# A change to a kernel

A Trainium2 kernel in raw Bass. Each change is traced through the code before it is run; then its result is given, and at the end why.

## The inputs

The reference program's inputs, by name, type and shape:

~~~text
L0_attn_a_x: float32 [4, 512, 256]
L0_attn_a_wq: float32 [256, 256]
L0_attn_a_bq: float32 [256]
L0_attn_a_wk: float32 [256, 64]
L0_attn_a_bk: float32 [64]
L0_attn_a_wv: float32 [256, 64]
L0_attn_a_bv: float32 [64]
L0_attn_a_wo: float32 [256, 256]
L0_attn_a_bo: float32 [256]
L0_attn_a_q_norm_scale: float32 [16]
L0_attn_a_k_norm_scale: float32 [16]
L0_attn_b_Wq: float32 [256, 256]
L0_attn_b_Wk: float32 [256, 256]
L0_attn_b_Wv: float32 [256, 256]
L0_attn_b_Wo: float32 [256, 256]
L0_attn_b_bank_weights: float32 [16, 4]
L0_attn_b_memories: float32 [4, 16, 16, 16]
L0_attn_b_memory_norms: float32 [4, 16, 16]
L0_ffn_Wr: float32 [256, 8]
L0_ffn_Wg: float32 [8, 256, 176]
L0_ffn_Wu: float32 [8, 256, 176]
L0_ffn_Wd: float32 [8, 176, 256]
~~~

## The kernel

This version passes the check below. Parts that the changes do not touch are left out, as marked.

~~~python
from contextlib import ExitStack
import numpy as np
import concourse.bass as bass
from concourse import mybir
ALU = mybir.AluOpType
ACT = mybir.ActivationFunctionType
AX = mybir.AxisListType
F32 = mybir.dt.float32
F16 = mybir.dt.float16
BF16 = mybir.dt.bfloat16
U32 = mybir.dt.uint32
I32 = mybir.dt.int32
P = 128
B, S, D = 4, 512, 256
NT = S // P
KC = D // P
NH, NG, HD = 16, 4, 16
REP = NH // NG
# ... lines 19 to 22 left out
NE, FI = 8, 176
# ... lines 24 to 27 left out
LN_EPS, RMS_EPS, MEM_EPS = 1e-5, 1e-6, 1e-6
MASKED = -1e30
# ... lines 30 to 41 stand in the diff
YS_ROWS = 2 * B * S + FILLERS * P
ROW = D + 2
# ... lines 44 to 50 stand in the diff
LAG = 2
NPR = 6
OUTPUT_BANKS = (5, 6)
class Work:
    HOP = 0.2
    def __init__(self):
        self.steps = {}
    def add(self, engine, rank, time, kind, *a, after=(), behind=(), lands=0.0, banks=(), emptied=None):
        self.steps[engine, kind, *a] = (rank, time, tuple(after), tuple(behind), lands, banks, emptied)
    def order(self):
# ... lines 61 to 69 left out
        while ready:
# ... lines 71 to 97 left out
            for u in users[s]:
                needs[u] -= 1
                if not needs[u]:
                    ready[u] = max([ends[p] + (self.HOP if p[0] != u[0] else 0.0) for p in self.steps[u][2]]
# ... lines 102 to 108 stand in the diff
    return iter([lo + (hi - lo) * (k + 0.5) / n for k in range(n)])
PE, ACTE, DVE, POOL, SP = "PE", "ACT", "DVE", "POOL", "SP"
F_BANKS, S_BANKS, M_BANKS, TAIL_BANKS = (0, 1, 2), (3, 4), (7,), (7, 5, 6)
def front(w, b, ranks):
# ... lines 113 to 119 stand in the diff
    for i in range(NT):
        w.add(ACTE, r(), 0.6, "f_apply", b, i, after=[(DVE, "f_scale", b)] + [(PE, "f_turn", b - 1)] * (b > 0)
              + [(ACTE, "f_apply", b, i - 1)] * (i > 0))
    w.add(PE, r(), 0.5, "f_turn", b, after=[(ACTE, "f_apply", b, NT - 1), (DVE, "constants")],
# ... lines 124 to 130 stand in the diff
    made = [(ACTE, "qkv", b, NT - 1)]
    w.add(POOL, r(), 3.8, "cosines", b, after=made + [(POOL, "constants")] + [(DVE, "queries", b - 1)] * (b > 0))
    w.add(DVE, r(), 2.0, "cosines", b, after=made + [(POOL, "constants")] + [(DVE, "queries", b - 1)] * (b > 0))
    w.add(ACTE, r(), 1.3, "square", b, after=made + [(DVE, "mean_square", b - 1)] * (b > 0))
    w.add(DVE, r(), 1.8, "mean_square", b, after=[(ACTE, "square", b)])
# ... lines 136 to 143 stand in the diff
          + [(SP, "place_keys", b - 2, g) for g in range(NG) if b >= 2])
    for g in range(NG):
# ... lines 146 to 152 stand in the diff
              banks=m, emptied=(ACTE, "queriesT", b, n))
# ... lines 154 to 178 left out
        last = NG * b + g - 2
# ... lines 180 to 200 left out
def norm(w, s, b, ranks, banks):
    r = lambda: next(ranks)
    last = before(s, b)
    for n in range(2):
        src = ([(DVE, "project", b, n)], [(DVE, "join", 0, b, n) if (0, b) in JOINED else (POOL, "add", 0, b, 1)],
               [(DVE, "mem_out", b, 2 * n), (DVE, "mem_out", b, 2 * n + 1)])[s]
        w.add(DVE, r(), 1.3, "stats", s, b, n, after=src + ([(POOL, "pow", *last), (DVE, "scale", *last)] if last else []))
    w.add(POOL, r(), 1.1, "pow", s, b, after=[(DVE, "stats", s, b, n) for n in range(2)]
          + ([(ACTE, "apply", *last, NT - 1)] if last else []))
    w.add(DVE, r(), 0.2, "scale", s, b, after=[(POOL, "pow", s, b)] + ([(ACTE, "apply", *last, NT - 1)] if last else []))
    if s == 1:
        old = [(PE, "turn", 1, b - 1, kc) for kc in range(KC) if b]
    else:
        old = [(POOL, "scatter", s // 2, b - 2, i, k) for i in range(NT) for k in range(2)] if b >= 2 else []
        if s == 2 and b < 2:
            old = [(POOL, "scatter", 0, b + 2, i, k) for i in range(NT) for k in range(2)]
    for i in range(NT):
        w.add(ACTE, r(), 0.6, "apply", s, b, i, after=[(DVE, "scale", s, b)] + old
              + [(ACTE, "apply", s, b, i - 1)] * (i > 0))
    if s != 1:
        w.add(SP, r(), 0.5, "copy", s, b, after=[(ACTE, "apply", s, b, NT - 1)], lands=2.5)
    for kc in range(KC):
        w.add(PE, r(), 0.55, "turn", s, b, kc, after=[(ACTE, "apply", s, b, NT - 1)], behind=[(PE, "turn", s, b, 0)] * kc, banks=banks,
              emptied=(ACTE, "turn", s, b, kc))
        w.add(ACTE, r(), 0.6, "turn", s, b, kc, after=[(PE, "turn", s, b, kc)]
              + ([(PE, "mq", b - 1, mc) for mc in range(KC) if b] if s == 1 else
                 [(PE, "router", last[0] // 2, last[1])] if last else []))
def route(w, f, b, ranks, banks):
    r = lambda: next(ranks)
    last = (f, b - 1) if b else (0, B - 1) if f else None
    prior = [(DVE, "place", *last), (DVE, "weigh", *last)] if last else []
    w.add(PE, r(), 1.9, "router", f, b, after=[(ACTE, "turn", 2 * f, b, kc) for kc in range(KC)], banks=banks,
# ... lines 233 to 239 stand in the diff
    for k in range(2):
        for i in range(NT):
# ... lines 242 to 260 stand in the diff
    w.add(SP, t(-4), 0.45, "load", f, j, after=src + used, behind=follow(SP, "load"), lands=2.3)
# ... lines 262 to 268 stand in the diff
    w.add(DVE, t(0), 0.75, "gate_up", f, j, after=[(ACTE, "gate_up", f, j)]
          + ([(PE, "hidden", f, j - 2)] if j >= 2 else []))
    w.add(PE, t(1), 0.25, "hidden", f, j, after=[(DVE, "gate_up", f, j)] + follow(PE, "hidden"), banks=banks["H"],
          emptied=(ACTE, "hidden", f, j))
    w.add(ACTE, t(1), 0.4, "hidden", f, j, after=[(PE, "hidden", f, j)] + ([(PE, "down", f, j - 2)] if j >= 2 else []))
    w.add(PE, t(2), 0.88, "down", f, j, after=[(ACTE, "hidden", f, j)] + follow(PE, "down"), banks=banks["Y"],
          emptied=(DVE, "down", f, j))
    w.add(DVE, t(2), 0.5, "down", f, j, after=[(PE, "down", f, j)]
          + ([(POOL, "down", *tile_before(f, j, NYO))] if j >= NYO or f else [(DVE, "banks")]))
    w.add(POOL, t(2), 1.25, "down", f, j, after=[(DVE, "down", f, j)], behind=follow(POOL, "down"), lands=2.5)
def tile_before(f, j, n):
    return (f, j - n) if j >= n else (f - 1, max(range(j % n, TILES, n)))
def combine(w, f, b, rank):
    done = tiles_with(b)
    rows = [(POOL, "down", f, j) for j in range(done - NYO, done)]
# ... lines 284 to 292 stand in the diff
def memory(w, b, lo, mid, hi):
# ... lines 294 to 309 left out
    for i in range(NT):
# ... lines 311 to 320 left out
        w.add(PE, times[i + 1], 0.6, "combT", b, i, after=[(POOL, "main", b, i, kc) for kc in range(KC)], banks=(3, 4),
              emptied=(ACTE, "combT", b, i))
        w.add(ACTE, times[i + 1], 0.4, "combT", b, i, after=[(PE, "combT", b, i)]
              + ([(PE, "mem_out", *divmod(t, NT))] if t >= 0 else []))
        w.add(PE, times[i + 2], 0.9, "mem_out", b, i, after=[(ACTE, "combT", b, i)], banks=(3, 4),
              emptied=(DVE, "mem_out", b, i))
        w.add(DVE, times[i + 2], 0.45, "mem_out", b, i, after=[(PE, "mem_out", b, i)])
UNIT, TURN = 1.25, 32.0
# ... lines 329 to 381 stand in the diff
              "turns": (2, NT, HD), "wo": (KC, D), "bo": (D,)}
LATE_PACK = {"wr": (KC, NE), "iota": (NE,), "base": (NE,), "before": (P,), "steps": (16,), "upto": (SEGS, SEGS),
             "tiles": (JL,), "next_expert": (SEGS,), "ids": (B, NT, 2), "pad_ids": (FILLERS,), "mwq": (KC, D), "mwo": (KC, D), "mem": (KC, NB * P), "mnorm": (KC, NB * HP),
             "bank": (KC, NB, HP)}
def width(pack):
    return sum(int(np.prod(shape)) for shape in pack.values())
def build(nc, x, first_pack, late_pack, norm_sums, experts, out):
# ... lines 389 to 391 left out
    ys = [nc.dram_tensor(f"ys{f}", (YS_ROWS, D), F32, kind="Internal").ap() for f in range(2)]
    with ExitStack() as ctx:
        def sb(name, shape, dt=F32):
            return ctx.enter_context(nc.sbuf_tensor(name, shape, dt))
        sems = []
        def sem(name):
            sems.append(ctx.enter_context(nc.semaphore(name)))
            return sems[-1]
# ... lines 400 to 410 left out
        first, late = views(first_rows[:], FIRST_PACK), views(late_rows[:], LATE_PACK)
# ... lines 412 to 447 left out
        kbd = sb("kbd", [P, NG, REP, S], F16)
# ... lines 449 to 471 left out
        part = sb("part", [P, B, NE], BF16)
# ... lines 473 to 476 left out
        pl_cmp = sb("pl_cmp", [P, NE, 16])
        pl_sum = sb("pl_sum", [P, SEGS, SEGS])
        pl_mask = sb("pl_mask", [P, JL, SEGS])
        pl_prod = sb("pl_prod", [P, JL, SEGS])
        pl_base = sb("pl_base", [P, JL])
# ... lines 482 to 487 stand in the diff
        th = sb("th", [P, 2, FI])
# ... lines 489 to 493 left out
        xm = rota[:].rearrange("p i h d -> p (i h d)")[:, 0:NT * D].rearrange("p (i c) -> p i c", i=NT)
        xmT = rotb[:].rearrange("p i h d -> p (i h d)")[:, 0:KC * S].rearrange("p (k s) -> p k s", k=KC)
# ... lines 496 to 503 stand in the diff
            .rearrange("p (u n c) -> p u n c", u=4, n=NB)
# ... lines 505 to 508 left out
        filled, taken = [sem(f"filled{n}") for n in range(8)], [sem(f"taken{n}") for n in range(8)]
        first_loaded, late_loaded, experts_loaded = sem("first_loaded"), sem("late_loaded"), sem("experts_loaded")
# ... lines 511 to 513 left out
        scales_ready, rope_ready, presets = sem("scales_ready"), sem("rope_ready"), sem("presets")
# ... lines 515 to 521 left out
        shift_ready, prob_used, o_ready = sem("shift_ready"), sem("prob_used"), sem("o_ready")
        var_ready, rstd_ready = [sem(f"var_ready{s}") for s in range(2)], [sem(f"rstd_ready{s}") for s in range(2)]
        nb_ready, n_ready = [sem(f"nb_ready{s}") for s in range(2)], [sem(f"n_ready{s}") for s in range(2)]
        gap_ready, e2_ready, chosen_ready = sem("gap_ready"), sem("e2_ready"), sem("chosen_ready")
        pos_ready = sem("pos_ready")
        scattered = [sem(f"scattered{n}") for n in range(2)]
        padded = sem("padded")
# ... lines 529 to 535 stand in the diff
        summed = sem("summed")
        stored = sem("stored")
        dve_step, pool_step = sem("dve_step"), sem("pool_step")
        def counted(eng, signal):
            count = [0]
            def link(ins):
                count[0] += 1
                ins.then_inc(signal, 1)
                eng.wait_ge(signal, count[0])
# ... lines 545 to 550 left out
        def made(eng, *step):
            bank, n = PLACE[step]
            eng.wait_ge(filled[bank], n)
            return bank
        def out_of(eng, *step):
            bank, n = PLACE[step]
            eng.wait_ge(taken[bank], n)
        def norms(s, b):
            return (b + 1) if s < 2 else B + b + 1
        def routes(f, b):
# ... lines 561 to 568 stand in the diff
        def combined(eng, f, b, halves=2):
            if (f, b) in JOINED:
                eng.wait_ge(joined, 2 * JOINED.index((f, b)) + halves)
            else:
                eng.wait_ge(added[b], 16 * 2 * sum((g, b) not in JOINED for g in range(f + 1)))
        with nc.Block() as block:
            @block.sync
            def _(sp):
# ... lines 577 to 580 left out
                def filler(n):
# ... lines 582 to 590 stand in the diff
                        sp.dma_start(norms_all, norm_sums).then_inc(norms_loaded, 16)
                        for e in range(0, NE, 2):
                            sp.dma_start(wexp[:, e:e + 2], experts[:, e:e + 2]).then_inc(experts_loaded, 16)
                    elif kind == "spare":
                        sp.wait_ge(zeros_ready, 1)
# ... lines 596 to 609 left out
                    elif kind == "copy":
                        s, b = a
                        sp.wait_ge(n_ready[0], norms(s, b))
# ... lines 613 to 631 stand in the diff
                                xrow[f, j + k] = v
                        if j >= NXIN:
                            wait_for_row(sp, f, j - NXIN)
                        elif f:
                            wait_for_row(sp, 0, max(range(j % NXIN, TILES, NXIN)))
                        sp.dma_start(xin[:, j % NXIN], xs[f][bass.ds(xrow[f, j], P)]).then_inc(xin_loaded[j % NXIN], 16)
                    elif kind == "fetch":
                        f, b, k = a
# ... lines 640 to 649 stand in the diff
                        sp.dma_start(out_v[b], xall[:, b * NT:(b + 1) * NT]).then_inc(stored, 16)
                sp.wait_ge(stored, 16 * B)
            @block.tensor
            def _(pe):
# ... lines 654 to 656 left out
                for kind, *a in ORDER[PE]:
# ... lines 658 to 795 left out
                    elif kind == "rank":
# ... lines 797 to 808 left out
                                           start=False, stop=True, skip_group_check=True)
# ... lines 810 to 816 stand in the diff
                            mm = pe.matmul(PS[:, bank, 0:NE], ones_b[:], part[:, c], start=(c == 0),
                                           stop=(c == batches - 1))
                        mm.then_inc(filled[bank], 1)
                    elif kind == "xT":
# ... lines 821 to 825 left out
                                              ident_f)
# ... lines 827 to 836 stand in the diff
                            for k, v in enumerate(nc.values_load_multi_w_load_instructions(
# ... lines 838 to 1056 left out
            def _(dve):
                link = counted(dve, dve_step)
                def statistics(t, h, stat, mv, veps):
                    for i in range(2):
                        last = dve.bn_stats(stat[:, 2 * h + i], xall[:, t + i])
                    link(last)
                    for i in range(2):
                        last = dve.bn_aggr(mv[:, 2 * h + i], stat[:, 2 * h + i])
                    link(last)
                    return dve.tensor_scalar(veps[:, 2 * h:2 * h + 2], mv[:, 2 * h:2 * h + 2, 1], LN_EPS, None, ALU.add)
# ... lines 1067 to 1075 stand in the diff
                                          ALU.mult).then_inc(scales_ready, 1)
                        dve.tensor_copy(ident_b[:], ident_f)
                        dve.tensor_copy(mask_b[:], first["mask"]).then_inc(masks_ready, 1)
# ... lines 1079 to 1219 left out
                    elif kind == "place":
                        f, b = a
                        bank = made(dve, "rank", f, b)
                        dve.tensor_tensor(slot[:], PS[:, bank, 0:NT * NE].rearrange("p (i e) -> p i e", i=NT),
                                          late["base"].unsqueeze(1).to_broadcast([P, NT, NE]), ALU.add)\
                           .then_inc(taken[bank], 1)
                        out_of(dve, "rank", f, b)
                        link(dve.tensor_tensor(slots[:], ceq[:], slot[:].unsqueeze(2).to_broadcast([P, NT, 2, NE]),
                                               ALU.mult))
# ... lines 1229 to 1296 stand in the diff
                        dve.tensor_tensor(bankw[:], late["bank"],
                                          bmax[:].unsqueeze(2).to_broadcast([P, KC, NB, HP]),
                                          ALU.subtract).then_inc(bank_shifted, 1)
# ... lines 1300 to 1347 left out
                    elif kind == "main":
# ... lines 1349 to 1353 left out
                        dve.tensor_tensor(
                            scl[:, u % 4].rearrange("p n (h d) -> p (n h) d", h=HP),
                            PS[:, bank].rearrange("p (n d) -> p n d", d=MD),
                            wgt[:, b % 2, i, kc].unsqueeze(2).to_broadcast([P, NB * HP, MD]), ALU.mult)\
# ... lines 1358 to 1367 stand in the diff
                        t = b * NT + i
                        dve.tensor_tensor(xall[:, t], xall[:, t], PS[:, bank, 0:D], ALU.add).then_inc(taken[bank], 1)
            @block.gpsimd
# ... lines 1371 to 1377 stand in the diff
                        link(pool.memset(ka[:].bitcast(U32), 0))
                        pool.memset(ka[:, :, :, HD:HD + 2], SHIFT)
# ... lines 1380 to 1385 stand in the diff
                            for q in range(2):
                                last = pool.tensor_tensor(
                                    rope[:, n, q], first["turns"][:, n],
                                    first["nscale"][:, n, q].unsqueeze(1).to_broadcast([P, NT, HD]), ALU.mult)
                        last.then_inc(rope_ready, 1)
# ... lines 1391 to 1421 left out
                        pool.tensor_copy(before_b[:], late["before"]).then_inc(before_ready, 1)
# ... lines 1423 to 1471 left out
    rows = lambda a, *shape: f(np.broadcast_to(a, (P, *shape)))
# ... lines 1473 to 1490 left out
    bank = g["L0_attn_b_bank_weights"]
# ... lines 1492 to 1507 left out
        "upto": rows(P * (seg[None, :] <= seg[:, None]), SEGS, SEGS), "tiles": rows(P * np.arange(JL), JL),
# ... lines 1509 to 1523 left out
~~~

## The check

Each version is built for the chip and then run in the instruction-level simulator with its race detector on. The run must end, and the outputs must be finite and agree with the reference within bounds. A version can fail by a data race, a semaphore race, a deadlock, NaN or inf, wrong values, a read of memory that it has not written, or a refusal by the build. The simulator fills memory that was never written with NaN and refuses most reads of bytes that still belong to an earlier tile.

## Change 1, to the kernel above

~~~diff
--- before.py
+++ after.py
@@ -30,12 +30,19 @@
 ATT_SCALE = HD ** -0.5
 REGION = B * S + P
 TILES = 2 * B * S // P + NE - 1
-BEFORE = 2 * (B - 1) * S
-EARLY = (BEFORE - NE * (P - 1) + P - 1) // P
-MIXED = BEFORE // P + NE - 1
-LATER = TILES - EARLY
-JE, JL = -(-EARLY // 4) * 4, -(-LATER // 4) * 4
+def full_tiles(batches):
+    return -(-(2 * batches * S - NE * (P - 1)) // P)
+STAGES = [(2, 0, full_tiles(2)), (3, full_tiles(2), full_tiles(3)), (B, full_tiles(3), TILES)]
+LAST = len(STAGES) - 1
+MIXED = 2 * (B - 1) * S // P + NE - 1
 SEGS = 2 * NE
+PLAN_N = [-(-(hi - lo) // 4) * 4 for _, lo, hi in STAGES]
+PLAN_E = [2 * sum(PLAN_N[:n]) for n in range(LAST + 1)]
+PLAN_R = [e + n for e, n in zip(PLAN_E, PLAN_N)]
+PLAN_PADS = 2 * sum(PLAN_N)
+JL = max(PLAN_N)
+def stage_of(j):
+    return next(n for n, (_, _, hi) in enumerate(STAGES) if j < hi)
 SPARE = NE
 XS_ROWS = NE * REGION + SPARE * P
 FILLERS = NE + SPARE
@@ -44,7 +51,6 @@
 WROW = 2 * 2 * FI + 2 * D
 DOWN = 2 * 2 * FI
 NXIN, NYO, NXT = 8, 4, 3
-PLAN_E, PLAN_R, PLAN_PADS = (0, 2 * JE), (JE, 2 * JE + JL), 2 * (JE + JL)
 UNITS = [(i, r, n) for i, n in ((3, 1), (2, 1), (1, 2), (0, 4)) for r in range(0, REP, n)]
 NU = len(UNITS)
 BU = NG * NU
@@ -102,7 +108,7 @@
                                    + [issued[p] for p in self.steps[u][3]])
         assert len(ends) == len(self.steps), sorted(set(self.steps) - set(ends))[:20]
         return orders, places
-JOINED = [(0, 0), (1, B - 1)]
+JOINED = [(0, 0)] + [(1, b) for b in range(B)]
 def tiles_with(b):
     return MIXED if b < B - 1 else TILES
 def spread(lo, hi, n):
@@ -113,7 +119,7 @@
     r = lambda: next(ranks)
     m = F_BANKS + M_BANKS if b == 0 else M_BANKS
     for h in range(2):
-        w.add(DVE, r(), 1.3, "f_stats", b, h, after=[(SP, "constants")] + [(POOL, "f_pow", b - 1)] * (b > 0))
+        w.add(DVE, r(), 1.3, "f_stats", b, h, after=[(SP, "load_x")] + ([(POOL, "f_pow", b - 1), (DVE, "queries", 0)] if b else []))
     w.add(POOL, r(), 1.1, "f_pow", b, after=[(DVE, "f_stats", b, 0), (DVE, "f_stats", b, 1)]
           + [(ACTE, "f_apply", b - 1, NT - 1)] * (b > 0))
     w.add(DVE, r(), 0.2, "f_scale", b, after=[(POOL, "f_pow", b)] + [(ACTE, "f_apply", b - 1, NT - 1)] * (b > 0))
@@ -124,7 +130,7 @@
           banks=m, emptied=(ACTE, "f_turn", b))
     w.add(ACTE, r(), 1.05, "f_turn", b, after=[(PE, "f_turn", b)] + [(PE, "qkv", b - 1, NT - 1)] * (b > 0))
     for i in range(NT):
-        w.add(PE, r(), 0.5, "qkv", b, i, after=[(ACTE, "f_turn", b), (ACTE, "constants"), (POOL, "constants")]
+        w.add(PE, r(), 0.5, "qkv", b, i, after=[(ACTE, "f_turn", b), (ACTE, "constants"), (POOL, "presets")]
               + [(PE, "qkv", b, i - 1)] * (i > 0), banks=m, emptied=(ACTE, "qkv", b, i))
         w.add(ACTE, r(), 0.66, "qkv", b, i, after=[(PE, "qkv", b, i)] + [(ACTE, "qkv", b, i - 1)] * (i > 0)
               + [(POOL, "cosines", b - 1), (DVE, "queries", b - 1)] * (b > 0 and i == 0))
@@ -136,8 +142,8 @@
     w.add(ACTE, r(), 3.2, "inv_rms", b, after=[(DVE, "mean_square", b)] + [(DVE, "queries", b - 1)] * (b > 0))
     w.add(DVE, r(), 1.5, "rotate", b, after=[(POOL, "cosines", b), (DVE, "cosines", b)])
     old = [(PE, "shiftedT", b - 2, NG - 1)] if b >= 2 else []
-    w.add(POOL, r(), 0.3, "clear", b, after=old + [(POOL, "constants"), (DVE, "constants")])
-    w.add(DVE, r(), 0.45, "keys", b, after=[(ACTE, "inv_rms", b), (DVE, "rotate", b), (POOL, "constants")]
+    w.add(POOL, r(), 0.3, "clear", b, after=old + [(POOL, "presets"), (DVE, "presets")])
+    w.add(DVE, r(), 0.45, "keys", b, after=[(ACTE, "inv_rms", b), (DVE, "rotate", b), (POOL, "presets")]
           + [(PE, "keysT", b - 1)] * (b > 0))
     w.add(PE, r(), 0.25, "keysT", b, after=[(DVE, "keys", b)], banks=m, emptied=(ACTE, "keysT", b))
     w.add(ACTE, r(), 0.6, "keysT", b, after=[(PE, "keysT", b)]
@@ -146,7 +152,7 @@
         w.add(SP, r(), 1.8, "place_keys", b, g, after=[(ACTE, "keysT", b)] + [(PE, "second", b - 1, g, NU - 1)] * (b > 0),
               behind=[(SP, "place_keys", b, g - 1)] * (g > 0), lands=1.8)
     w.add(DVE, r(), 1.25, "queries", b, after=[(ACTE, "inv_rms", b), (DVE, "rotate", b), (DVE, "keys", b),
-                                               (DVE, "constants")] + old)
+                                               (DVE, "presets")] + old)
     for n in range(2):
         w.add(PE, r(), 0.45, "queriesT", b, n, after=[(DVE, "queries", b), (POOL, "clear", b)],
               behind=[(PE, "queriesT", b, 0)] * n,
@@ -233,7 +239,7 @@
           emptied=(DVE, "top2", f, b))
     w.add(DVE, r(), 2.4, "top2", f, b, after=[(PE, "router", f, b)] + prior)
     w.add(ACTE, r(), 0.25, "choose", f, b, after=[(DVE, "top2", f, b)])
-    w.add(DVE, r(), 0.9, "choose", f, b, after=[(DVE, "top2", f, b)])
+    w.add(DVE, r(), 0.9, "choose", f, b, after=[(DVE, "top2", f, b), (SP, "load_late")])
     w.add(PE, r(), 0.5, "rank", f, b, after=[(DVE, "choose", f, b)], banks=banks, emptied=(DVE, "place", f, b))
     w.add(DVE, r(), 0.9, "weigh", f, b, after=[(ACTE, "choose", f, b), (DVE, "choose", f, b)])
     w.add(DVE, r(), 1.0, "place", f, b, after=[(PE, "rank", f, b)], behind=[(DVE, "weigh", f, b)])
@@ -242,19 +248,20 @@
             w.add(POOL, r(), 1.25, "scatter", f, b, i, k, after=[(DVE, "place", f, b), (DVE, "weigh", f, b)]
                   + [(SP, "copy", 2 * f, b)] * k, lands=2.5)
 def release(w, f, n, rank, banks):
-    w.add(PE, rank, 0.3, "count", f, n, after=[(DVE, "choose", f, b) for b in range(B - 1 + n)], banks=banks,
-          emptied=(DVE, "plan", f, n))
-    w.add(DVE, rank, 4.0, "plan", f, n, after=[(PE, "count", f, n)]
-          + ([(DVE, "plan", f, 0)] if n else [(DVE, "down", f - 1, TILES - 1)] if f else []))
-    if n:
-        w.add(SP, rank, 4.0, "pads", f, after=[(DVE, "plan", f, 1)], lands=2.5)
+    w.add(PE, rank, 0.3, "count", f, n, after=[(DVE, "choose", f, b) for b in range(STAGES[n][0])], banks=banks,
+          emptied=(DVE, "plan", f, n, 3 if n == 1 else 0))
+    prior = [(DVE, "plan", f, n - 1, 3)] if n else [(DVE, "down", f - 1, TILES - 1)] if f else [(DVE, "presets")]
+    for part, time in enumerate((1.6, 1.7 if n == LAST else 1.2, 1.7 if n == LAST else 1.2, 1.4)[:4 - (n == LAST)]):
+        w.add(DVE, rank, time, "plan", f, n, part, after=[(DVE, "plan", f, n, part - 1)] if part else
+              [(PE, "count", f, n)] + prior)
+    if n == LAST:
+        w.add(SP, rank, 9.0, "pads", f, after=[(DVE, "plan", f, n, 2)], lands=2.5)
 def tile(w, f, j, rank, gap, banks):
     t = lambda k: rank + gap * k
-    early = j < EARLY
-    b0, b1 = (0, B - 1) if early else (B - 1, B)
-    src = [(DVE, "plan", f, 1 - early)] + [(POOL, "scatter", f, b, i, k) for b in range(b0, b1) for i in range(NT)
-                                           for k in range(2)]
-    if not early:
+    n = stage_of(j)
+    src = [(DVE, "plan", f, n, 2)] + [(POOL, "scatter", f, b, i, k) for b in range(STAGES[n][0]) for i in range(NT)
+                                      for k in range(2)]
+    if n == LAST:
         src += [(SP, "pads", f)]
     used = [(POOL, "down", *tile_before(f, j, NXIN))] if j >= NXIN or f else []
     follow = lambda e, kind: [(e, kind, f, j - 1)] if j else []
@@ -262,7 +269,7 @@
     w.add(PE, t(-1), 0.27, "xT", f, j, after=[(SP, "load", f, j)] + follow(PE, "xT"), banks=banks["X"],
           emptied=(ACTE, "xT", f, j))
     w.add(ACTE, t(-1), 0.4, "xT", f, j, after=[(PE, "xT", f, j)] + ([(PE, "gate_up", f, j - NXT)] if j >= NXT else []))
-    w.add(PE, t(0), 1.28, "gate_up", f, j, after=[(ACTE, "xT", f, j), (SP, "constants")] + follow(PE, "gate_up"),
+    w.add(PE, t(0), 1.28, "gate_up", f, j, after=[(ACTE, "xT", f, j), (SP, "load_late")] + follow(PE, "gate_up"),
           banks=banks["G"], emptied=(DVE, "gate_up", f, j))
     w.add(ACTE, t(0), 0.35, "gate_up", f, j, after=[(PE, "gate_up", f, j)]
           + ([(DVE, "gate_up", f, j - 2)] if j >= 2 else []))
@@ -284,9 +291,11 @@
     n = JOINED.index((f, b)) if (f, b) in JOINED else None
     for k in range(2):
         if n is None:
-            w.add(POOL, rank + 0.1 * k, 1.4, "add", f, b, k, after=rows + [(POOL, "add", f, b, 0)] * k, lands=6.0)
+            w.add(POOL, rank + 0.1 * k, 1.4, "add", f, b, k, after=rows + [(POOL, "add", f, b, 0)] * k,
+                  behind=[(POOL, "pow", 1, 0)], lands=8.0)
         else:
-            w.add(SP, rank, 0.5, "fetch", f, b, k, after=rows + [(DVE, "join", *JOINED[n - 1], 1)] * n, lands=3.5)
+            w.add(SP, rank, 0.5, "fetch", f, b, k, after=rows + ([(DVE, "join", *JOINED[n - 2], 1)] if n >= 2 else []),
+                  lands=4.0)
     for h in range(2 * (n is not None)):
         w.add(DVE, rank, 1.4, "join", f, b, h, after=[(SP, "fetch", f, b, k) for k in range(2)],
               behind=[(DVE, "join", f, b, 0)] * h)
@@ -329,53 +338,56 @@
 def plan_work():
     w = Work()
     unit = lambda u: UNIT * u
-    w.add(SP, -999, 4.0, "constants", lands=6.0)
-    w.add(ACTE, -999, 2.6, "constants", after=[(SP, "constants")])
-    w.add(DVE, -999, 1.0, "constants", after=[(SP, "constants")])
-    w.add(POOL, -999, 8.0, "constants", after=[(DVE, "constants")])
-    w.add(POOL, unit(6), 2.0, "late", after=[(SP, "constants"), (POOL, "constants")])
-    w.add(DVE, unit(7), 0.6, "bank_shift", after=[(SP, "constants")])
-    w.add(ACTE, unit(7), 0.3, "banks", after=[(DVE, "bank_shift")])
-    w.add(DVE, unit(8), 3.0, "banks", after=[(ACTE, "banks")])
-    w.add(SP, unit(8), 4.0, "spare", after=[(POOL, "late")])
+    w.add(SP, -999, 0.5, "load_x", lands=4.5)
+    w.add(SP, -998, 0.5, "constants", behind=[(SP, "load_x")], lands=6.0)
+    w.add(SP, -997, 6.5, "load_late", behind=[(SP, "constants")], lands=12.0)
+    w.add(ACTE, -999, 2.4, "constants", after=[(SP, "constants")])
+    w.add(DVE, -999, 3.0, "presets")
+    w.add(DVE, -800, 0.9, "constants", after=[(SP, "constants"), (DVE, "presets")])
+    w.add(POOL, -999, 6.3, "presets")
+    w.add(POOL, -800, 1.2, "constants", after=[(DVE, "constants"), (POOL, "presets")])
+    w.add(POOL, unit(6), 0.6, "late", after=[(SP, "load_late"), (POOL, "constants")])
+    for k, time in enumerate((0.5, 2.6)):
+        w.add(DVE, unit(16), time, ("bank_shift", "banks")[k], after=[((SP, "load_late"), (ACTE, "banks"))[k],
+                                                                      (DVE, "queries", 0)])
+    w.add(ACTE, unit(16), 0.3, "banks", after=[(DVE, "bank_shift")])
+    w.add(SP, unit(8), 8.0, "spare", after=[(POOL, "late"), (SP, "place_keys", 0, NG - 1)])
     tail = unit(BU * B)
     for b in range(B):
         lo = unit(BU * (b - 1) + 2)
         front(w, b, spread(-900, -100, 64) if b == 0 else spread(lo, unit(BU * b - 5), 64))
         scores(w, b, unit)
         t0 = unit(BU * (b + 1) + NU + 1 + LAG)
-        t1 = unit(BU * (b + 1) + 36)
+        t1 = unit(BU * (b + 1) + (26 if b == B - 2 else 36))
         if b == B - 1:
             t0, t1 = tail, tail + 1
         back(w, b, spread(t0, t0 + 0.3 * (t1 - t0), 8))
         m = M_BANKS if b < B - 1 else TAIL_BANKS
         norm(w, 0, b, spread(t0 + 0.3 * (t1 - t0), t0 + 0.7 * (t1 - t0), 16), m)
         route(w, 0, b, spread(t0 + 0.7 * (t1 - t0), t1, 16), m)
-    release(w, 0, 0, tail - 1, M_BANKS)
-    release(w, 0, 1, tail + 2, TAIL_BANKS)
+    release(w, 0, 0, unit(BU * (B - 1) + 8), M_BANKS)
+    release(w, 0, 1, unit(BU * (B - 1) + 28), M_BANKS)
+    release(w, 0, 2, tail + 2, TAIL_BANKS)
     for j in range(TILES):
-        if j < EARLY:
-            tile(w, 0, j, tail + 20 + 3 * j, 3, {"X": (2,), "G": (0, 1), "H": (2,), "Y": (2,)} if j < 7 else
-                 {"X": (2,), "G": (0, 1), "H": (3,), "Y": (4,)})
-        else:
-            late = 8 * max(0, j - MIXED)
-            tile(w, 0, j, tail + 20 + 3 * j + late, 3, {"X": (2,), "G": (0, 1), "H": (3,), "Y": (4,)})
+        rank = tail + 20 + 3 * j + 8 * max(0, j - MIXED)
+        rest = (2, 3, 4) if j < STAGES[LAST][1] else (2, 3, 4, 7)
+        tile(w, 0, j, rank, 3, {"X": rest, "G": (0, 1), "H": rest, "Y": rest})
     start = tail + 20 + 3 * MIXED
     for b in range(B):
         combine(w, 0, b, start - 20 + b)
         t = start + TURN * b
         memory(w, b, t - 18, t, t + TURN)
-        norm(w, 2, b, spread(t + TURN, t + TURN + 8, 16), (7,))
-        route(w, 1, b, spread(t + TURN + 8, t + TURN + 18, 16), (7,))
+        norm(w, 2, b, spread(t + TURN, t + TURN + 6, 16), (7,))
+        route(w, 1, b, spread(t + TURN + 6, t + TURN + 12, 16), (7,))
     last = start + TURN * (B + 1)
-    release(w, 1, 0, start + TURN * B, (7,))
-    release(w, 1, 1, start + TURN * B + 19, (7,))
+    for n, (batches, _, _) in enumerate(STAGES):
+        release(w, 1, n, start + TURN * batches + 13, (7,))
     for j in range(TILES):
-        tile(w, 1, j, last + 3 * j, 3, {"X": (6,), "G": (1, 2), "H": (6,), "Y": (5,)} if j < EARLY else
-             {"X": (3,), "G": (1, 2), "H": (4,), "Y": (5,)})
+        rest = (3, 4, 5, 6) if j < STAGES[LAST][1] else (3, 4, 5, 6, 7)
+        tile(w, 1, j, last + 3 * j, 3, {"X": rest, "G": (1, 2), "H": rest, "Y": rest})
     for b in range(B):
         combine(w, 1, b, last + 2 * TILES + b)
-        w.add(SP, last + 3 * TILES, 0.5, "store", b, after=[(DVE, "join", 1, b, 1) if (1, b) in JOINED else (POOL, "add", 1, b, 1)], lands=4.0)
+        w.add(SP, last + 2 * TILES + b + 0.5, 0.5, "store", b, after=[(DVE, "join", 1, b, 1)], lands=4.0)
     return w
 ORDER, PLACE = plan_work().order()
 FIRST_PACK = {"ident": (P,), "wqkv": (KC, QKV), "bqkv": (QKV,), "mask": (P,), "nscale": (2, 2, HD),
@@ -482,6 +494,7 @@
         pl_tiles, pl_upto = sb("pl_tiles", [P, SEGS]), sb("pl_upto", [P, SEGS])
         pl_lo, pl_hi, pl_skip = sb("pl_lo", [P, SEGS + 1]), sb("pl_hi", [P, SEGS]), sb("pl_skip", [P, SEGS])
         pl_full, pl_all, pl_tmp = sb("pl_full", [P, NE]), sb("pl_all", [P, NE]), sb("pl_tmp", [P, NE])
+        pl_done = sb("pl_done", [P, NE])
         plan = sb("plan", [P, PLAN_PADS + NE], I32)
         xin = sb("xin", [P, NXIN, ROW])
         xTt = sb("xTt", [P, NXT, D])
@@ -496,8 +509,8 @@
         mexp = sq[:].rearrange("p i h d -> p (i h d)")[:, 0:KC * S].rearrange("p (k s) -> p k s", k=KC)
         sig = qT1[:].rearrange("p b g s -> p (b g s)").bitcast(F32)\
             .rearrange("p (b k s) -> p b k s", b=2, k=KC)
-        fetched = kbd[:].rearrange("p g r s -> p (g r s)").bitcast(F32)[:, 0:2 * NT * D]\
-            .rearrange("p (k i c) -> p k i c", k=2, i=NT)
+        fetched = kbd[:].rearrange("p g r s -> p (g r s)").bitcast(F32)\
+            .rearrange("p (n k i c) -> p n k i c", n=2, k=2, i=NT)
         den = sb("den", [P, NT, KC, NB * HP])
         wgt = sb("wgt", [P, 2, NT, KC, NB * HP])
         scl = qa[:].rearrange("p b i h d -> p (b i h d)").bitcast(F32)\
@@ -529,7 +542,8 @@
         xin_loaded = [sem(f"xin_loaded{n}") for n in range(NXIN)]
         tanh_ready = sem("tanh_ready")
         y_stored = [sem(f"y_stored{n}") for n in range(NYO)]
-        added, fetched_rows, joined = [sem(f"added{b}") for b in range(B)], sem("fetched_rows"), sem("joined")
+        added, joined = [sem(f"added{b}") for b in range(B)], sem("joined")
+        fetched_rows = [sem(f"fetched_rows{n}") for n in range(2)]
         plan_ready = sem("plan_ready")
         copied = [sem(f"copied{n}") for n in range(2)]
         neg_ready, mexp_ready = sem("neg_ready"), sem("mexp_ready")
@@ -561,8 +575,6 @@
             return B * f + b + 1
         def scattered_rows(eng, f, b):
             eng.wait_ge(scattered[b % 2], 16 * 2 * NT * ((routes(f, b) + 1) // 2))
-        def tiles_of(n):
-            return range(EARLY) if n == 0 else range(EARLY, TILES)
         def wait_for_row(eng, f, j):
             n = j % NYO
             eng.wait_ge(y_stored[n], 16 * (f * len(range(n, TILES, NYO)) + j // NYO + 1))
@@ -582,9 +594,11 @@
                     return zeros[:, n:n + ROW]
                 xrow = {}
                 for kind, *a in ORDER[SP]:
-                    if kind == "constants":
+                    if kind == "load_x":
                         sp.dma_start(xall[:, 0:NT], x_v[0]).then_inc(x_loaded[0], 16)
+                    elif kind == "constants":
                         sp.dma_start(first_rows[:], first_pack).then_inc(first_loaded, 16)
+                    elif kind == "load_late":
                         for b in range(1, B):
                             sp.dma_start(xall[:, b * NT:(b + 1) * NT], x_v[b]).then_inc(x_loaded[b], 16)
                         sp.dma_start(late_rows[:], late_pack).then_inc(late_loaded, 16)
@@ -613,19 +627,20 @@
                         sp.dma_start(xn[:, b % 2, :, 1, 0:D], xn[:, b % 2, :, 0, 0:D]).then_inc(copied[b % 2], 16)
                     elif kind == "pads":
                         (f,) = a
-                        sp.wait_ge(plan_ready, 2 * f + 2)
+                        sp.wait_ge(plan_ready, (LAST + 1) * (f + 1))
                         for e0 in range(0, NE, 4):
                             for k, v in enumerate(value(PLAN_PADS + e0, XS_ROWS - P)):
                                 sp.dma_start(xs[f][bass.ds(v, P)], filler(e0 + k)).then_inc(padded, 16)
                     elif kind == "load":
                         f, j = a
-                        n = int(j >= EARLY)
-                        i = j - tiles_of(n)[0]
+                        n = stage_of(j)
+                        batches, first_tile, _ = STAGES[n]
+                        i = j - first_tile
                         if i == 0:
-                            sp.wait_ge(plan_ready, 2 * f + n + 1)
-                            for b in range(B - 1 + n):
+                            sp.wait_ge(plan_ready, (LAST + 1) * f + n + 1)
+                            for b in range(batches):
                                 scattered_rows(sp, f, b)
-                            if n:
+                            if n == LAST:
                                 sp.wait_ge(padded, 16 * (2 * SPARE + NE * (f + 1)))
                         if i % 4 == 0:
                             for k, v in enumerate(value(PLAN_R[n] + i, XS_ROWS - P)):
@@ -640,10 +655,10 @@
                         for j in range(tiles_with(b) - NYO, tiles_with(b)):
                             wait_for_row(sp, f, j)
                         n = JOINED.index((f, b))
-                        if n:
-                            sp.wait_ge(joined, 2 * n)
-                        sp.dma_start(fetched[:, k], ys[f][2 * S * b:2 * S * (b + 1)]
-                                     .rearrange("(i p k) c -> k p i c", i=NT, k=2)[k]).then_inc(fetched_rows, 16)
+                        if n >= 2:
+                            sp.wait_ge(joined, 2 * (n - 1))
+                        sp.dma_start(fetched[:, n % 2, k], ys[f][2 * S * b:2 * S * (b + 1)]
+                                     .rearrange("(i p k) c -> k p i c", i=NT, k=2)[k]).then_inc(fetched_rows[n % 2], 16)
                     elif kind == "store":
                         (b,) = a
                         combined(sp, 1, b)
@@ -810,7 +825,7 @@
                         mm.then_inc(filled[bank], 1)
                     elif kind == "count":
                         f, n = a
-                        batches = B - 1 + n
+                        batches = STAGES[n][0]
                         pe.wait_ge(chosen_ready, routes(f, batches - 1))
                         bank = room(pe, kind, f, n)
                         for c in range(batches):
@@ -827,10 +842,10 @@
                         mm.then_inc(filled[bank], 1)
                     elif kind == "gate_up":
                         f, j = a
-                        n = int(j >= EARLY)
-                        i = j - tiles_of(n)[0]
+                        n = stage_of(j)
+                        i = j - STAGES[n][1]
                         if i == 0:
-                            pe.wait_ge(plan_ready, 2 * f + n + 1)
+                            pe.wait_ge(plan_ready, (LAST + 1) * f + n + 1)
                             if j == 0 and f == 0:
                                 pe.wait_ge(experts_loaded, 16 * NE // 2)
                         if i % 4 == 0:
@@ -1067,9 +1082,10 @@
                 def turned(n, q, nh):
                     return rope[:, n, q].unsqueeze(2).to_broadcast([P, NT, nh, HD])
                 for kind, *a in ORDER[DVE]:
-                    if kind == "constants":
+                    if kind == "presets":
                         dve.memset(qa[:].bitcast(U32), 0).then_inc(presets, 1)
                         dve.memset(pl_lo[:, SEGS:], float(NE * REGION))
+                    elif kind == "constants":
                         dve.wait_ge(first_loaded, 16)
                         dve.tensor_copy(ident_h[:], ident_f).then_inc(ident_ready, 1)
                         dve.tensor_scalar(first["nscale"][:, :, 0], first["nscale"][:, :, 0], ATT_SCALE, None,
@@ -1229,68 +1245,91 @@
                         link(dve.tensor_reduce(posf[:], slots[:], AX.X, ALU.add))
                         dve.tensor_copy(pos[:, f, b], posf[:]).then_inc(pos_ready, 1)
                     elif kind == "plan":
-                        f, n = a
+                        f, n, piece = a
                         bank = made(dve, "count", f, n)
                         count = PS[:, bank, 0:NE]
                         steps = late["steps"].unsqueeze(1).to_broadcast([P, NE, 16])
-                        if n == 0 and f:
-                            made(dve, "down", f - 1, TILES - 1)
-                        segs, tiles = (NE, JE) if n == 0 else (SEGS, JL)
+                        segs, tiles = SEGS if n == LAST else NE, PLAN_N[n]
+                        own = (pl_tiles if n == LAST else pl_full)[:, 0:segs]
                         mask, prod = pl_mask[:, 0:tiles, 0:segs], pl_prod[:, 0:tiles, 0:segs]
-                        if n == 0:
+                        if piece == 0 and n < LAST:
+                            if n == 0 and f:
+                                made(dve, "down", f - 1, TILES - 1)
                             link(dve.tensor_scalar(pl_tmp[:], count, float(1 - P), None, ALU.add))
                             link(dve.tensor_tensor(pl_cmp[:], pl_tmp[:].unsqueeze(2).to_broadcast([P, NE, 16]), steps,
                                                    ALU.is_gt))
                             link(dve.tensor_reduce(pl_full[:], pl_cmp[:], AX.X, ALU.add))
-                            own = pl_full
-                            dve.tensor_scalar(pl_skip[:, 0:NE], own[:], -float(P), float(REGION), ALU.mult, ALU.add)
-                        else:
+                            if n:
+                                link(dve.tensor_tensor(pl_full[:], pl_full[:], pl_done[:], ALU.subtract))
+                                dve.scalar_tensor_tensor(pl_skip[:, 0:NE], own, -float(P), pl_hi[:, 0:NE],
+                                                         ALU.mult, ALU.add)
+                            else:
+                                dve.tensor_scalar(pl_skip[:, 0:NE], own, -float(P), float(REGION), ALU.mult, ALU.add)\
+                                   .then_inc(taken[bank], 1)
+                        elif piece == 0:
                             dve.tensor_tensor(plan[:, PLAN_PADS:], count, late["base"], ALU.add)
                             link(dve.tensor_tensor(pl_cmp[:], count.unsqueeze(2).to_broadcast([P, NE, 16]), steps,
                                                    ALU.is_gt))
                             dve.tensor_reduce(pl_tmp[:], pl_cmp[:], AX.X, ALU.add).then_inc(taken[bank], 1)
-                            out_of(dve, "count", f, 1)
+                            out_of(dve, "count", f, n)
                             dve.tensor_tensor(pl_tiles[:, NE:], pl_tmp[:], pl_all[:], ALU.subtract)
                             link(dve.scalar_tensor_tensor(pl_hi[:, NE:], pl_tmp[:], float(P), late["base"],
                                                           ALU.mult, ALU.add))
                             dve.tensor_tensor(pl_skip[:, NE:], pl_lo[:, NE + 1:], pl_hi[:, NE:], ALU.subtract)
-                            own = pl_tiles
-                        link(dve.tensor_tensor(pl_sum[:, 0:segs, 0:segs], own[:].unsqueeze(1).to_broadcast([P, segs, segs]),
-                                               late["upto"][:, 0:segs, 0:segs], ALU.mult))
-                        link(dve.tensor_reduce(pl_upto[:, 0:segs], pl_sum[:, 0:segs, 0:segs], AX.X, ALU.add))
-                        link(dve.tensor_tensor(mask, pl_upto[:, 0:segs].unsqueeze(1).to_broadcast([P, tiles, segs]),
-                                               late["tiles"][:, 0:tiles].unsqueeze(2).to_broadcast([P, tiles, segs]),
-                                               ALU.is_le))
-                        link(dve.tensor_tensor(prod, mask, late["next_expert"][:, 0:segs].unsqueeze(1)
-                                               .to_broadcast([P, tiles, segs]), ALU.mult))
-                        link(dve.tensor_reduce(pl_base[:, 0:tiles], prod, AX.X, ALU.add))
-                        dve.tensor_copy(plan[:, PLAN_E[n]:PLAN_E[n] + tiles], pl_base[:, 0:tiles])
-                        link(dve.tensor_tensor(prod, mask, pl_skip[:, 0:segs].unsqueeze(1)
-                                               .to_broadcast([P, tiles, segs]), ALU.mult))
-                        link(dve.tensor_reduce(pl_base[:, 0:tiles], prod, AX.X, ALU.add))
-                        rows = plan[:, PLAN_R[n]:PLAN_R[n] + tiles]
-                        if n == 0:
-                            dve.tensor_tensor(rows, pl_base[:, 0:tiles], late["tiles"][:, 0:tiles], ALU.add)\
-                               .then_inc(plan_ready, 1)
-                            link(dve.tensor_tensor(pl_cmp[:], count.unsqueeze(2).to_broadcast([P, NE, 16]), steps,
-                                                   ALU.is_gt))
-                            dve.tensor_reduce(pl_all[:], pl_cmp[:], AX.X, ALU.add).then_inc(taken[bank], 1)
-                            link(dve.scalar_tensor_tensor(pl_tmp[:], pl_full[:], -float(P), pl_upto[:, 0:NE],
+                        if piece == 0:
+                            link(dve.tensor_tensor(pl_sum[:, 0:segs, 0:segs], own.unsqueeze(1)
+                                                   .to_broadcast([P, segs, segs]), late["upto"][:, 0:segs, 0:segs],
+                                                   ALU.mult))
+                            link(dve.tensor_reduce(pl_upto[:, 0:segs], pl_sum[:, 0:segs, 0:segs], AX.X, ALU.add))
+                        elif piece == 1:
+                            link(dve.tensor_tensor(mask, pl_upto[:, 0:segs].unsqueeze(1).to_broadcast([P, tiles, segs]),
+                                                   late["tiles"][:, 0:tiles].unsqueeze(2)
+                                                   .to_broadcast([P, tiles, segs]), ALU.is_le))
+                            link(dve.tensor_tensor(prod, mask, late["next_expert"][:, 0:segs].unsqueeze(1)
+                                                   .to_broadcast([P, tiles, segs]), ALU.mult))
+                            link(dve.tensor_reduce(pl_base[:, 0:tiles], prod, AX.X, ALU.add))
+                            link(dve.tensor_copy(plan[:, PLAN_E[n]:PLAN_E[n] + tiles], pl_base[:, 0:tiles]))
+                        elif piece == 2:
+                            link(dve.tensor_tensor(prod, mask, pl_skip[:, 0:segs].unsqueeze(1)
+                                                   .to_broadcast([P, tiles, segs]), ALU.mult))
+                            link(dve.tensor_reduce(pl_base[:, 0:tiles], prod, AX.X, ALU.add))
+                            rows = plan[:, PLAN_R[n]:PLAN_R[n] + tiles]
+                            if n == 0:
+                                dve.tensor_tensor(rows, pl_base[:, 0:tiles], late["tiles"][:, 0:tiles], ALU.add)\
+                                   .then_inc(plan_ready, 1)
+                            else:
+                                link(dve.tensor_tensor(pl_base[:, 0:tiles], pl_base[:, 0:tiles],
+                                                       late["tiles"][:, 0:tiles], ALU.add))
+                                dve.tensor_scalar(rows, pl_base[:, 0:tiles], pl_lo[:, 0:1], None, ALU.add)\
+                                   .then_inc(plan_ready, 1)
+                        else:
+                            if n == 1:
+                                link(dve.tensor_tensor(pl_cmp[:], count.unsqueeze(2).to_broadcast([P, NE, 16]), steps,
+                                                       ALU.is_gt))
+                                dve.tensor_reduce(pl_all[:], pl_cmp[:], AX.X, ALU.add).then_inc(taken[bank], 1)
+                            link(dve.scalar_tensor_tensor(pl_tmp[:], own, -float(P), pl_upto[:, 0:NE],
                                                           ALU.mult, ALU.add))
-                            link(dve.tensor_scalar(pl_tmp[:], pl_tmp[:], -1.0 / P, float(EARLY), ALU.mult, ALU.add))
-                            link(dve.scalar_tensor_tensor(pl_tmp[:], pl_tmp[:], 0.0, pl_full[:], ALU.max, ALU.min))
-                            out_of(dve, "count", f, 0)
-                            dve.tensor_tensor(pl_tiles[:, 0:NE], pl_all[:], pl_tmp[:], ALU.subtract)
-                            dve.scalar_tensor_tensor(pl_lo[:, 0:NE], pl_tmp[:], float(P), late["base"], ALU.mult, ALU.add)
-                            dve.scalar_tensor_tensor(pl_lo[:, NE:SEGS], pl_all[:], float(P), late["base"],
-                                                     ALU.mult, ALU.add)
-                            link(dve.scalar_tensor_tensor(pl_hi[:, 0:NE], pl_all[:], float(P), late["base"],
+                            link(dve.tensor_scalar(pl_tmp[:], pl_tmp[:], -1.0 / P, float(STAGES[n][2] - STAGES[n][1]),
+                                                   ALU.mult, ALU.add))
+                            if n == 0:
+                                link(dve.scalar_tensor_tensor(pl_done[:], pl_tmp[:], 0.0, own, ALU.max, ALU.min))
+                            else:
+                                link(dve.scalar_tensor_tensor(pl_tmp[:], pl_tmp[:], 0.0, own, ALU.max, ALU.min))
+                                link(dve.tensor_tensor(pl_done[:], pl_done[:], pl_tmp[:], ALU.add))
+                                out_of(dve, "count", f, n)
+                            link(dve.scalar_tensor_tensor(pl_lo[:, 0:NE], pl_done[:], float(P), late["base"],
                                                           ALU.mult, ALU.add))
-                            link(dve.tensor_tensor(pl_skip[:, 0:NE], pl_lo[:, 1:NE + 1], pl_hi[:, 0:NE], ALU.subtract))
-                        else:
-                            link(dve.tensor_tensor(pl_base[:, 0:tiles], pl_base[:, 0:tiles], late["tiles"], ALU.add))
-                            dve.tensor_scalar(rows, pl_base[:, 0:tiles], pl_lo[:, 0:1], None, ALU.add)\
-                               .then_inc(plan_ready, 1)
+                            if n == 0:
+                                link(dve.tensor_tensor(pl_hi[:, 0:NE - 1], pl_lo[:, 1:NE], pl_lo[:, 0:NE - 1],
+                                                       ALU.subtract))
+                            else:
+                                dve.tensor_tensor(pl_tiles[:, 0:NE], pl_all[:], pl_done[:], ALU.subtract)
+                                dve.scalar_tensor_tensor(pl_lo[:, NE:SEGS], pl_all[:], float(P), late["base"],
+                                                         ALU.mult, ALU.add)
+                                link(dve.scalar_tensor_tensor(pl_hi[:, 0:NE], pl_all[:], float(P), late["base"],
+                                                              ALU.mult, ALU.add))
+                                link(dve.tensor_tensor(pl_skip[:, 0:NE], pl_lo[:, 1:NE + 1], pl_hi[:, 0:NE],
+                                                       ALU.subtract))
                     elif kind == "bank_shift":
                         dve.wait_ge(late_loaded, 16)
                         link(dve.tensor_reduce(bmax[:], late["bank"].rearrange("p k n h -> p k h n"), AX.X, ALU.max))
@@ -1358,10 +1397,11 @@
                            .then_inc(taken[bank], 1)
                     elif kind == "join":
                         f, b, n = a
-                        dve.wait_ge(fetched_rows, 32 * (JOINED.index((f, b)) + 1))
+                        m = JOINED.index((f, b))
+                        dve.wait_ge(fetched_rows[m % 2], 32 * (m // 2 + 1))
                         x2 = xall[:, b * NT + 2 * n:b * NT + 2 * n + 2]
-                        link(dve.tensor_tensor(x2, x2, fetched[:, 0, 2 * n:2 * n + 2], ALU.add))
-                        dve.tensor_tensor(x2, x2, fetched[:, 1, 2 * n:2 * n + 2], ALU.add).then_inc(joined, 1)
+                        link(dve.tensor_tensor(x2, x2, fetched[:, m % 2, 0, 2 * n:2 * n + 2], ALU.add))
+                        dve.tensor_tensor(x2, x2, fetched[:, m % 2, 1, 2 * n:2 * n + 2], ALU.add).then_inc(joined, 1)
                     elif kind == "mem_out":
                         b, i = a
                         bank = made(dve, kind, b, i)
@@ -1371,7 +1411,7 @@
             def _(pool):
                 link = counted(pool, pool_step)
                 for kind, *a in ORDER[POOL]:
-                    if kind == "constants":
+                    if kind == "presets":
                         pool.memset(mhalf[:], -0.5)
                         pool.memset(ones_h[:], 1.0)
                         pool.memset(ones_b[:], 1.0)
@@ -1380,6 +1420,7 @@
                         pool.memset(vaug[:], 1.0).then_inc(presets, 1)
                         pool.memset(kbd[:].bitcast(U32), 0).then_inc(kbd_cleared, 1)
                         pool.memset(zeros[:, 0:ROW - 1], 0.0)
+                    elif kind == "constants":
                         pool.wait_ge(first_loaded, 16)
                         pool.wait_ge(scales_ready, 1)
                         for n in range(2):
~~~

### Trace

1. Hunks in order.
- Constants: `STAGES`, `LAST`, `PLAN_N`, `PLAN_E`, `PLAN_R`, `PLAN_PADS`, `JL`, `stage_of` replace `EARLY`, `JE`, `LATER`.
- `JOINED` grows to (0,0) and all four (1,b).
- `front`: `f_stats` depends on `load_x`; several steps depend on `presets`.
- `choose` gains `load_late`. `release` splits `plan` into pieces. `tile` uses stages.
- `gate_up`, `combine`, `plan_work`: new dependencies, ranks and PSUM bank lists.
- `pl_done` is a new buffer. `fetched` becomes two slots over `kbd`. `fetched_rows` becomes two semaphores.
- SP: `load_x`, `constants`, `load_late`, `pads`, `load`, `fetch`. PE: `count`, `gate_up`.
- DVE: `presets`/`constants`, `plan` in pieces, `join`. Pool: `presets`/`constants`.

2. Constants by hand. `full_tiles(2)` = ceil((2048 - 1016)/128) = 9 and `full_tiles(3)` = ceil(2056/128) = 17. `TILES` = 39 and `MIXED` = 31. The stages are (2,0,9), (3,9,17), (4,17,39). `PLAN_N` = [12, 8, 24], `PLAN_E` = [0, 24, 40], `PLAN_R` = [12, 32, 64], `PLAN_PADS` = 88. The three ranges [0,24), [24,40), [40,88) do not overlap, and pads take 88 to 95 of a 96-wide `plan`. `JL` = 24 covers every `tiles`.

3. Does the double `fetched` fit? `kbd` holds 4·4·512 fp16, which is 4096 fp32 per partition, and the view needs 2·2·4·256 = 4096. It fits exactly. Rows for batch 0 of f = 0 come from tiles 27 to 30, in the last stage, which waits for scatters of all four batches, so attention's use of `kbd` precedes the first fetch.

4. Can the fetch and join counts mix? Slot n % 2 has its own semaphore. For n = 0, 2, 4 the wait is 32, 64, 96 on `fetched_rows[0]`; for n = 1, 3 it is 32, 64 on the other. Fetch n = 2 waits `joined` ≥ 2, join 0 complete; n = 4 waits 6, joins 0 to 2. Two DMAs of 16 each make the full 32, and no later fetch to a slot starts before its join. Nothing wrong here as long as the joins run in order, which their ranks favour.

5. Do the `taken` increments match `emptied`? `release` names `(DVE, "plan", f, n, 3 if n == 1 else 0)`. In the code, n = 0 increments on the `pl_skip` write of piece 0, n = 1 increments at piece 3 on `pl_all`, and n = 2 at piece 0 on `pl_tmp`. One each, in the named pieces. `plan_ready` gets one increment per stage, and SP and PE wait (LAST+1)·f + n + 1: 1, 2, 3 then 4, 5, 6. Counts agree.

6. Stage 0, f = 0, piece 0. `pl_full` becomes the per-expert number of full tiles. `dve.tensor_scalar(pl_skip[:, 0:NE], own[:]...` in the old form is now `own, -float(P), float(REGION)`, reading only `pl_full`. Pieces 1 and 2 read `pl_skip[:, 0:8]`, all written. Linked steps separate the accesses.

7. Stage 0, piece 3. `pl_tmp` = -128·own + upto = 128·(exclusive prefix); then 9 - prefix, clamped into [0, own], gives `pl_done`. `pl_lo[:, 0:NE]` is written whole. Then `dve.tensor_tensor(pl_hi[:, 0:NE - 1], pl_lo[:, 1:NE], pl_lo[:, 0:NE - 1], ALU.subtract)` writes indices 0 to 6 of `pl_hi`. Index 7 gets nothing.

8. Stage 1, piece 0. `pl_full` is recomputed less `pl_done`. Then `dve.scalar_tensor_tensor(pl_skip[:, 0:NE], own, -float(P), pl_hi[:, 0:NE], ALU.mult, ALU.add)` reads indices 0 to 7 of `pl_hi`. Who wrote index 7 before this at f = 0?
- The DVE `presets` branch clears `qa` and `pl_lo[:, SEGS:]`, not `pl_hi`.
- The Pool `presets` branch lists `mhalf`, `ones_h`, `ones_b`, `ka`, `vaug`, `kbd`, `zeros`.
- The other `pl_hi` writes are `pl_hi[:, NE:]` in stage 2 piece 0 and `pl_hi[:, 0:NE]` in stage 1 piece 3, both later.
- The previous version wrote `pl_hi[:, 0:NE]` before any read, so it needed no preset; the diff adds none. Some Pool and DVE lines are left out, but none of the changed lines supplies the write.
So column 7 is unwritten, and the simulator holds NaN there.

9. Does the mask hide it? In stage 1 piece 2, `prod` is `mask * pl_skip`. For expert 7 the mask is `pl_upto[7] <= 128·t`. The prefix over all experts is at least the eight tiles needed, so the mask is 0 for t = 0..7. But 0 · NaN is NaN, so every one of the eight `pl_base` sums becomes NaN. Adding `late["tiles"]` and `pl_lo[:, 0:1]` keeps it, and `rows` is converted to int32 in `plan`. SP's `value(PLAN_R[1] + i, XS_ROWS - P)` then takes these as row offsets for tiles 9 to 16, outside any sane bound. The failure is independent of schedule and input.

10. Remaining places. Is `late` landed before `choose` and `plan` read it? DVE waits `late_loaded` in `bank_shift`, ranked at unit(16) = 20, against `choose` of batch 0 past unit(44+13); the planner's dependency on `load_late` agrees. The `presets` split only moves instructions; their increments are unchanged.

11. PSUM: tile bank lists such as `(2, 3, 4, 7)` are served by `PLACE` with `filled` and `taken` counts; the order generator is partly left out, so no conflict is asserted. `pl_hi` at f = 1 holds old values in column 7, harmless since masked, so only f = 0 is affected.

12. Weighing. The unwritten `pl_hi[:, NE-1]` read in stage 1 of f = 0 is certain and met early, before any tile of that stage is loaded. The expected first report is the read of never-written memory, or the bad offset derived from it; the nearest alternative is a NaN report on the way.

Verdict before the run: it reads memory that it has not written, or goes out of bounds (chance of passing: 5 in 100).

### Result

The version read memory that it had not written, or went out of bounds.

~~~text
RuntimeError: Attempt to read data for sbuf tensor pl_hi (id: 85) accessed memory that's partially uninitialized
~~~

## Trying a fix

Step 8 found it: the message's tensor `pl_hi` is "partially uninitialized" because column `NE - 1` lacks a writer before stage 1 reads `pl_hi[:, 0:NE]`. A finite preset suffices, as the mask zeroes that column; widening the stage 0 subtraction would read unwritten `pl_lo[:, NE]`.

~~~diff
--- before.py
+++ after.py
@@ -1086,4 +1086,5 @@
                         dve.memset(qa[:].bitcast(U32), 0).then_inc(presets, 1)
                         dve.memset(pl_lo[:, SEGS:], float(NE * REGION))
+                        dve.memset(pl_hi[:, NE - 1:NE], 0.0)
                     elif kind == "constants":
                         dve.wait_ge(first_loaded, 16)
~~~

Stage 0 writes columns 0 to 6 and the preset supplies column 7, so the stage 1 read is complete. At least eight tiles remain for stage 1, hence expert 7's mask is zero for all eight tiles and 0.0 adds nothing. Many linked DVE steps separate the memset from its reader, and it adds no count or space. The remaining risk is a fault hidden behind this one, in the two fetch slots or the left-out scheduling and waits. Chance of passing: 80 in 100.

The patched version passed the check.

The run confirms that column 7 was the only unwritten part that stage 1 needed, and that the two fetch slots and the left-out waits held in the simulator; the patched version was not run on a chip. The patch cures the fault: the read now meets a written, finite value. It adds no wait and gives up no part of the change. The printed code shows no second place to mend.

## Why change 1 failed

The deciding rule is the check's: a DVE instruction may not read memory never written, even where the value is later multiplied by zero. Before the change, the first plan wrote the whole range `pl_hi[:, 0:NE]` and nothing read the buffer earlier, so these lines needed no preset.

On a chip the outcome of the failing version is unclear (not run): finite leftover bytes would be multiplied by zero, while a NaN or inf pattern would reach every stage 1 row offset.

The trace in hindsight. Steps 7 and 8 decided it. The result settles step 8's doubt that left-out lines might write column 7. Step 3 is false where it says "Rows for batch 0 of f = 0 come from tiles 27 to 30": the fetch only waits for those four, one per `y_stored` slot, and its rows may lie in any of tiles 0 to 30; its closure still holds, since tiles 27 to 30 belong to the last stage. Step 6 is false where it says that pieces 1 and 2 read `pl_skip[:, 0:8]`: only piece 2 reads it, while piece 1 works from `pl_upto` and `late["next_expert"]`; its closure still holds. Step 9's NaN and bad row offsets were not reached, because the read itself was refused; what `value` does with such an offset is left out, so that part was a guess. Step 11 rested on partly left-out order code.

To carry over. When a change makes a later stage read a buffer that an earlier stage fills, compare the written and read column ranges, and look for a first write of every column read, even if a mask later multiplies it by zero. Differences of neighbours leave the last column out.
